# A change to a kernel

A Trainium2 kernel in raw Bass. Each change is traced through the code before it is run; then its result is given, and at the end why.

## The inputs

From the reference program:

~~~python
kernel_name = 'mk_adaln_ffn_d4_seqx_r8_fb1cd3'
~~~

The reference program's inputs, by name, type and shape:

~~~text
x: float32 [4, 256, 256]
fside_BxSxS_0: float32 [4, 256, 256]
cond_512: float32 [4, 64]
L0_cond_w: float32 [256]
L0_cond_u: float32 [256]
L0_ffn_w_gate: float32 [1024, 256]
L0_ffn_w_up: float32 [1024, 256]
L0_ffn_w_down: float32 [256, 1024]
L1_cond_w: float32 [256]
L1_cond_u: float32 [256]
L1_ffn_rw1: float32 [256, 128]
L1_ffn_rw2: float32 [128, 8]
L1_ffn_w1: float32 [8, 256, 1024]
L1_ffn_b1: float32 [8, 1024]
L1_ffn_w2: float32 [8, 1024, 256]
L1_ffn_b2: float32 [8, 256]
L2_cond_w: float32 [256]
L2_cond_u: float32 [256]
L2_ffn_wq_gate: int32 [704, 256]
L2_ffn_s_gate: float32 [704]
L2_ffn_wq_up: int32 [704, 256]
L2_ffn_s_up: float32 [704]
L2_ffn_wq_down: int32 [256, 704]
L2_ffn_s_down: float32 [256]
L3_cond_w: float32 [256]
L3_cond_u: float32 [256]
L3_ffn_ln_w: float32 [256]
L3_ffn_ln_b: float32 [256]
L3_ffn_W1: float32 [1024, 256]
L3_ffn_b1: float32 [1024]
L3_ffn_W2: float32 [256, 1024]
L3_ffn_b2: float32 [256]
~~~

## The kernel

This version passes the check below. Parts that the changes do not touch are left out, as marked.

~~~python
from contextlib import ExitStack
import concourse.bass as bass
from concourse import mybir
P = 128
ALU = mybir.AluOpType
ACT = mybir.ActivationFunctionType
F32 = mybir.dt.float32
BF16 = mybir.dt.bfloat16
I32 = mybir.dt.int32
I16 = mybir.dt.int16
U32 = mybir.dt.uint32
AX = mybir.AxisListType
MAGIC = 1.5 * 2.0 ** 23
def bass_adaln_ffn_stack(nc: bass.Bass, A, out: bass.AP):
    B, S, C = A["x_bsc"].shape[0], 256, 256
    NT = B * S
    T = NT // P
    KC = C // P
# ... lines 19 to 21 left out
    E = A["moe_w1"].shape[0]
    HI = A["moe_w1"].shape[2]
    IC = HI // P
# ... lines 25 to 29 left out
    RING = 3
    TILES = (2 * NT + E) // P + E
    with ExitStack() as ctx:
        def sb(name, shape, dt=F32):
            return ctx.enter_context(nc.sbuf_tensor(name, shape, dt))
# ... lines 35 to 41 left out
        y1 = sb("y1", [P, T, C])
# ... lines 43 to 46 left out
        ratio = sb("ratio", [P, 2, KC, NT])
        yT = sb("yT", [P, KC, NT])
        big = sb("big", [P, 16384])
        small = sb("small", [P, 1200])
        wu = sb("wu", [P, 2, L, KC])
        ew = sb("ew", [P, L, KC])
        cond = sb("cond", [P, B, A["cond"].shape[1]])
        tf = sb("tf", [P, 4, B])
        identf = sb("identf", [P, P])
        identb = sb("identb", [P, P], BF16)
        pick = sb("pick", [P, P], BF16)
        onesf = sb("onesf", [P, P])
        magic = sb("magic", [P, 2])
        w3T = sb("w3T", [P, 2, KC * H3], BF16)
        ps = [ctx.enter_context(nc.psum_tensor(f"bank{i}", [P, 512], F32)) for i in range(8)]
        wgu = big[:, 0:4096].rearrange("p (m k h) -> p m k h", m=2, k=KC)
        wd = big[:, 4096:6144].rearrange("p (c n) -> p c n", c=HC0)
        wgu_t = big[:, 6144:8192].bitcast(BF16).rearrange("p (m k h) -> p m k h", m=2, k=KC)
        wd_t = big[:, 8192:9216].bitcast(BF16).rearrange("p (c n) -> p c n", c=HC0)
        z = big[:, 9216:13312].rearrange("p (t h) -> p t h", t=4)
        q0T = big[:, 13312:14336].bitcast(BF16).rearrange("p (k t) -> p k t", k=KC)
        q2T = [big[:, w:w + 512].bitcast(BF16).rearrange("p (c t) -> p c t", c=HC0) for w in (14336, 14848)]
        squares = yT[:, 1, 0:512].bitcast(BF16)
        POOL_SUMS = (5, 6, 7)
        den = [df, nf]
        y0t = ratio[:, 0].rearrange("p k t -> p (k t)").rearrange("p (t c) -> p t c", t=T)
        rt1 = ratio[:, 1].rearrange("p k t -> p (k t)").rearrange("p (t c) -> p t c", t=T)
        dc = [w3T[:, k].bitcast(F32) for k in range(2)]
        r0 = [big[:, 13312:14336], big[:, 14336:15360], yT[:, 0], yT[:, 0]]
        swept = [(df, db, nf, nb), (yT[:, 0], yT[:, 1], big[:, 11264:12288], big[:, 12288:13312])]
        swept += [swept[0], swept[0]]
# ... lines 78 to 87 stand in the diff
        qd = scr[:, 3072:4608].rearrange("p (c n) -> p c n", c=HC2)
        sdrow = scr[:, 4608:4864]
        lnw = scr[:, 4864:5120]
        brf = scr[:, 5120:6400]
        lnb = scr[:, 6400:6656]
        br = scr[:, 6656:7296].bitcast(BF16)
        G = T // 2
        h2T = [big[:, 1536 * j:1536 * (j + 1)].rearrange("p (c t) -> p c t", c=HC2) for j in range(2)]
        silu2 = [big[:, 3072 + 256 * j:3328 + 256 * j] for j in range(3)]
        y3 = [big[:, 3840 + 512 * j:4352 + 512 * j] for j in range(2)]
        res = big[:, 4864:5888].bitcast(BF16).rearrange("p (t c) -> p t c", t=T)
        xh = big[:, 5888:6400].rearrange("p (t c) -> p t c", t=2)
        hb = big[:, 6400:6656].bitcast(BF16).rearrange("p (t c) -> p t c", t=2)
        hq = [big[:, 6656 + 256 * j:6912 + 256 * j].bitcast(BF16).rearrange("p (t c) -> p t c", t=2) for j in range(2)]
        hqT = [big[:, 7168 + 256 * j:7424 + 256 * j].bitcast(BF16).rearrange("p (k t) -> p k t", k=KC) for j in range(2)]
        a3 = [big[:, 7680 + 512 * j:8192 + 512 * j].bitcast(BF16) for j in range(2)]
        gl3 = [big[:, 8704 + 512 * j:9216 + 512 * j].bitcast(BF16) for j in range(2)]
        m3 = big[:, 9728:10752]
        q3 = [big[:, 10752 + 512 * j:11264 + 512 * j].bitcast(BF16) for j in range(2)]
        q3T = [big[:, 11776 + 512 * j:12288 + 512 * j].bitcast(BF16).rearrange("p (c t) -> p c t", c=HC3) for j in range(2)]
        ob = [big[:, 12800 + 128 * j:12928 + 128 * j].bitcast(BF16) for j in range(2)]
        ob2 = big[:, 13056:13184].bitcast(BF16)
        b1t = big[:, 13312:13824].bitcast(BF16)
# ... lines 111 to 122 left out
        rw1 = sb("rw1", [P, KC, P])
        rw2 = sb("rw2", [P, E])
        cb = sb("cb", [2 * E, C])
        xg = sb("xg", [P, 3, C])
        ygT = sb("ygT", [P, 2, KC, P])
        nident = ygT[:, 0, 0]
        yo = sb("yo", [P, 2, C])
        squares0 = [xg[:, j // 2].bitcast(BF16)[:, (j % 2) * C:(j % 2 + 1) * C] for j in range(6)] + \
                   [yo[:, 0].bitcast(BF16)[:, j * C:(j + 1) * C] for j in range(2)]
        zeros = sb("zeros", [P, C])
        tri = sb("tri", [P, P])
        XG = nc.dram_tensor("slot_rows", (TILES * P, C), F32, kind="Internal").ap()
        YG = nc.dram_tensor("slot_outputs", (TILES * P, C), F32, kind="Internal").ap()
# ... lines 136 to 145 left out
        rmax = small[:, 640:648]
        rsum = small[:, 648:656]
        gc = small[:, 656:784].rearrange("p (t m e) -> p t m e", t=T, m=2)
        tmp64 = small[:, 784:848].rearrange("p (t e) -> p t e", t=T)
        rt = sb("rt", [P, 6, T * E])
# ... lines 151 to 156 stand in the diff
        iota_t = sb("iota_t", [P, TILES])
        tcmp = sb("tcmp", [P, TILES, E])
        ex3 = small[:, 864:1120].rearrange("p (k n) -> p k n", k=4)
        ex_w = [ex3, tcmp[:].rearrange("p t e -> p (t e)").rearrange("p (k n) -> p k n", k=3)]
        te_ = sb("te_", [P, 3, TILES])
        table = sb("table", [P, 2 * TILES + E], I32)
        crow = sb("crow", [P, E])
        crow_f = sb("crow_f", [P, 1])
        crow_i = sb("crow_i", [P, 1], U32)
        sgu = small[:, 848:860].rearrange("p (m c) -> p m c", m=2)
        st3 = small[:, 1120:1168].rearrange("p (t s) -> p t s", t=T)
        mv3 = small[:, 1168:1184].rearrange("p (t s) -> p t s", t=T)
# ... lines 169 to 175 stand in the diff
            stat_sq stat_max stat_tok pow_ready scale_ready q_magic q_tr qT_ready gu_ready
# ... lines 177 to 183 stand in the diff
        ld_yr = [sem(f"ld_yr_{i}") for i in range(T)]
        block = ctx.enter_context(nc.Block())
        turns = ["x0"]
        for p in range(G):
            turns += [(p, c) for c in range(HC2)]
            if p == 0:
                turns += ["x1", "x2"]
            elif p + 2 < G:
# ... lines 192 to 195 left out
        def freed(turn):
            n = turns.index(turn) - 3
            if n < 0:
                return None
            last = turns[n]
# ... lines 201 to 211 stand in the diff
            dve.wait_ge(s["down_ready"], i + 1 if i >= T - 2 else 2 * (i // 2) + 2)
            ve.scalar_tensor_tensor(x[:, i], down_bank(i), fx[:, 1, i:i + 1], x[:, i],
                                    ALU.mult, ALU.add).then_inc(s["x_l0"], 1)
        def transpose_w3(pe, te):
            pe.wait_ge(s["w3q"], 2)
            for b in range(4):
                bank = ps[b][:].bitcast(BF16)
                for j in range(8):
                    if b < 2:
                        src = w3q[:, 0, j * C + b * P:j * C + (b + 1) * P]
# ... lines 222 to 224 left out
                    ins = te.transpose(bank[:, j * P:(j + 1) * P], src, identb[:])
                ins.then_inc(s["w3t"], 1)
        @block.sync
        def _(sp):
            sp.dma_start(cond[:], A["cond"].unsqueeze(0).to_broadcast([P, B, A["cond"].shape[1]])).then_inc(s["ld_small"], 16)
            sp.dma_start(wu[:], A["wu_cols"]).then_inc(s["ld_small"], 16)
            kT = A["kT"].rearrange("(k p) t -> p k t", p=P)
            sp.dma_start(v[:, 0], kT[:, 0]).then_inc(s["ld_v"], 16)
            sp.dma_start(v[:, 1], kT[:, 1]).then_inc(s["ld_v1"], 16)
            for m, n in enumerate(("gateT", "upT")):
                sp.dma_start(wgu[:, m], A[n].rearrange("(k p) h -> p k h", p=P)).then_inc(s["ld_wgu"], 16)
            sp.dma_start(wd, A["downT"].rearrange("(c p) n -> p c n", p=P)).then_inc(s["ld_wd"], 16)
            sp.dma_start(x[:], A["x_bsc"].rearrange("b (s p) c -> p (b s) c", p=P)).then_inc(s["ld_x"], 16)
            sp.dma_start(rw1[:], A["rw1"].rearrange("(k p) n -> p k n", p=P)).then_inc(s["ld_router"], 16)
            sp.dma_start(rw2[:], A["rw2"]).then_inc(s["ld_router"], 16)
            sp.dma_start(cb[E:2 * E, :], A["moe_b2"]).then_inc(s["ld_b2"], 16)
            sp.dma_start(sgu, A["s_gu"]).then_inc(s["ld_sgu"], 16)
            sp.wait_ge(s["zeroed"], 1)
# ... lines 243 to 248 stand in the diff
                if e >= RING:
                    last = sp.value_load(table[0:1, 2 * TILES + e - RING:2 * TILES + e - RING + 1], min_val=1, max_val=TILES)
                    sp.wait_ge(s["ps2_ready"], last)
# ... lines 252 to 261 stand in the diff
                sp.dma_start(out_v[:, i], x[:, i]).then_inc(s["stored"], 16)
            sp.wait_ge(s["stored"], 16 * T)
        @block.gpsimd
        def _(pool):
            gp = nc.gpsimd
            steps = [0]
            def link(ins):
                steps[0] += 1
                ins.then_inc(s["pool_step"], 1)
                pool.wait_ge(s["pool_step"], steps[0])
            gp.memset(zeros[:], 0.0).then_inc(s["zeroed"], 1)
            gp.memset(tri[:], 1.0)
            gp.memset(reset, 1.0)
            gp.memset(identf[:], 0.0)
            gp.memset(nident, 0.0)
            gp.memset(onesf[:], 1.0)
            gp.memset(magic[:, 0:1], MAGIC)
            gp.memset(magic[:, 1:2], -MAGIC)
            gp.memset(pexp, -0.5)
            for w in (decay0[0], decay0[1], template):
# ... lines 282 to 287 stand in the diff
                             pattern=[[1, P]], channel_multiplier=-1)
            gp.memset(reset.rearrange("p (e t) -> p e t", t=T)[:, :, 0:1], 0.0).then_inc(s["iota_done"], 1)
            link(gp.affine_select(out=identf[:], in_=identf[:], compare_op=ALU.not_equal, fill=1.0, base=0,
                                  pattern=[[-1, P]], channel_multiplier=1))
            gp.affine_select(out=nident, in_=nident, compare_op=ALU.not_equal, fill=-1.0, base=0,
                             pattern=[[-1, P]], channel_multiplier=1)
            gp.tensor_copy(identb[:], identf[:]).then_inc(s["consts"], 1)
            def make_g(n):
                l, k = (n // KC) % 2, n % KC
                pool.wait_ge(s["euk_ready"], n + 1)
                link(gp.tensor_tensor(g[:, l, k], g[:, l, k], ek[:, k], ALU.subtract))
                if n == 5:
                    pool.wait_ge(s["gv_used"], 1)
                gp.tensor_tensor(gv, g[:, l, k], v[:, k], ALU.mult).then_inc(s["gv_ready"], 1)
                if n in POOL_SUMS:
                    pool.wait_ge(s["gv_ready"], n - 3)
            def sum_den(n):
                pool.wait_ge(s["scanned"], 2 * POOL_SUMS.index(n) + 1)
                link(gp.tensor_tensor(den[n % 2], den[n % 2], db[:], ALU.add))
                gp.tensor_tensor(den[n % 2], den[n % 2], g[:, (n // KC) % 2, n % KC], ALU.add).then_inc(s["den_sum"], 1)
            def sum_num(n):
                num = ratio[:, (n // KC) % 2, n % KC]
                pool.wait_ge(s["scanned"], 2 * POOL_SUMS.index(n) + 2)
                link(gp.tensor_tensor(num, num, nb[:], ALU.add))
                gp.tensor_tensor(num, num, gv, ALU.add).then_inc(s["num_sum"], 1)
            def power(i, src_sem, n, dst, src, dst_sem):
                pool.wait_ge(src_sem, n)
                gp.tensor_tensor(dst, src, pexp[:, 0:dst.shape[1]], ALU.pow).then_inc(dst_sem, 1)
# ... lines 316 to 322 left out
            for i in range(T):
                for k in range(2):
                    gp.indirect_dma_start(out=XG, out_offset=bass.IndirectOffsetOnAxis(ap=posi[:, k, i:i + 1], axis=0),
                                          in_=y1[:, i], in_offset=None).then_inc(s["scattered"], 16)
# ... lines 327 to 338 left out
            gp.tensor_copy(br[96:P], brf[96:P]).then_inc(s["br_ready"], 1)
            pool.wait_ge(s["br_ready"], 1)
            for m in range(2):
# ... lines 342 to 345 left out
                gp.tensor_tensor(w3q[:, m].rearrange("p (n j) -> p n j", j=32), w3v, half, ALU.subtract).then_inc(s["w3q"], 1)
            for b in range(2):
                pool.wait_ge(yg_stored[b], 16 * (TILES // 2))
            pool.wait_ge(s["crow_ready"], 1)
            pool.wait_ge(s["ratio_ready"], 4)
            gp.indirect_dma_start(out=cb[0:E, :], out_offset=None, in_=YG,
                                  in_offset=bass.IndirectOffsetOnAxis(ap=crow_i[0:E, :], axis=0)).then_inc(s["ld_cb"], 16)
# ... lines 353 to 360 left out
        def _(act):
            sc = nc.scalar
            steps = [0]
            def link(ins):
                steps[0] += 1
                ins.then_inc(s["act_step"], 1)
                act.wait_ge(s["act_step"], steps[0])
# ... lines 368 to 371 left out
            sc.activation(tf[:, 1], tf[:, 0], ACT.Exp).then_inc(s["tf_ready"], 1)
            def exp_k(k):
                act.wait_ge(s["ek_raw"], k + 1)
                sc.activation(ek[:, k], ek[:, k], ACT.Exp).then_inc(s["ek_ready"], 1)
            def euk(n):
                act.wait_ge(s["clamped"], n + 1)
                sc.activation(g[:, (n // KC) % 2, n % KC], g[:, (n // KC) % 2, n % KC], ACT.Exp).then_inc(s["euk_ready"], 1)
            def decay_of(n):
                if n >= 2:
                    act.wait_ge(s["swept"], 4 if n == 2 else 12)
                sc.activation(decay0[n], template, ACT.Copy, scale=ew[:, n // KC, n % KC:n % KC + 1]).then_inc(s["decay_ready"], 1)
            def invert(n):
# ... lines 384 to 388 left out
                sc.activation(r0[n], r0[n], ACT.Exp, scale=-1.0).then_inc(s["r0_ready"], 1)
            def ternary(m):
# ... lines 391 to 393 left out
                sc.activation(dst, src, ACT.Sign, bias=magic[:, 1:2]).then_inc(s["w_ternary"], 1)
# ... lines 395 to 397 left out
            for b in range(B):
                ins = sc.activation(decay[:, b * S + 1:(b + 1) * S], tf[:, 2, b:b + 1].to_broadcast([P, S - 1]), ACT.Copy,
                                    scale=ew[:, 0, 0:1])
# ... lines 401 to 418 left out
            for b in range(B):
                yb = y0t[:, 2 * b:2 * b + 2]
                sc.activation(yb, yb, ACT.Copy, scale=tf[:, 0, b:b + 1]).then_inc(s["sx_ready"], 1)
# ... lines 422 to 437 left out
            for i in range(T):
                sc.activation(y0t[:, i], y0t[:, i], ACT.Identity, bias=magic[:, 0:1],
                              scale=kq[:, i:i + 1]).then_inc(s["q_magic"], 1)
            decay_of(3)
            def silu(i):
                for h in range(2):
# ... lines 444 to 447 left out
                    sc.activation(silu0[:, n % 2], ps[6 - 2 * (n % 2)][:], ACT.Silu,
                                  scale=fx[:, 0, i:i + 1]).then_inc(s["silu_ready"], 1)
# ... lines 450 to 454 left out
            def offset(i):
                act.wait_ge(s["scale2"], i // 2 + 1)
                sc.activation(z[:, i % 4], z[:, i % 4], ACT.Identity, bias=magic[:, 0:1],
                              scale=kq[:, i:i + 1]).then_inc(s["q2_magic"], 1)
            def evict(i):
                for h in range(2):
# ... lines 461 to 463 left out
                    sc.activation(q2T[i % 2][:, 4 * h:4 * h + 4], ps[h][:].rearrange("p (c t) -> p c t", c=4),
                                  ACT.Identity, bias=magic[:, 1:2]).then_inc(s["q2T_ready"], 1)
# ... lines 466 to 486 left out
            sc.preload_act_table(ACT.Sigmoid)
            for i in range(T):
                act.wait_ge(s["x_l0"], i + 1)
                sc.activation(y1[:, i], x[:, i], ACT.Sigmoid).then_inc(s["sig1"], 1)
            for h in range(2):
                for k in range(KC):
                    act.wait_ge(s["y1_tr"], 2 * h + k + 1)
                    sc.activation(yT[:, k, h * 512:(h + 1) * 512], ps[4 + 2 * h + k][:], ACT.Copy).then_inc(s["yT_ready"], 1)
            for h in range(2):
                act.wait_ge(s["rh_ready"], h + 1)
                sc.activation(hrT[:, h * 512:(h + 1) * 512], ps[h][:], ACT.Gelu).then_inc(s["rh_gelu"], 1)
            act.wait_ge(s["lg_shift"], 1)
            sc.activation(pr, lg, ACT.Exp).then_inc(s["lg_exp"], 1)
            for n in range(4, 2 * L):
                euk(n)
            for h in range(2):
                act.wait_ge(s["gcT_tr"], h + 1)
                sc.activation(gcT[:, h * 512:(h + 1) * 512], ps[4 + h][0:2 * E, :], ACT.Copy).then_inc(s["gcT_ready"], 1)
# ... lines 505 to 510 stand in the diff
                    act.wait_ge(s["xt_ready"], j - 2)
                act.dma_start(xg[:, j % 3], XG[j * P:(j + 1) * P, :]).then_inc(ld_xg[j % 3], 16)
            def copy_xT(j):
                act.wait_ge(s["xt_ready"], j + 1)
# ... lines 515 to 525 stand in the diff
                act.wait_ge(s["gv_ready"], 4)
                act.dma_start(w3nat[0].rearrange("p (c k) -> p c k", c=HC3),
                              A["w3a"].rearrange("(p c) k -> p c k", c=HC3)).then_inc(s["ld_w3"], 16)
                act.dma_start(w3nat[1].rearrange("p (c k) -> p c k", c=KC),
                              A["w3b"].rearrange("(c p) k -> p c k", p=P)).then_inc(s["ld_w3"], 16)
            def load_l2():
                for m, n in enumerate(("q_gateT", "q_upT")):
                    act.dma_start(qgu[:, m].bitcast(I32), A[n].rearrange("(k p) h -> p k h", p=P)).then_inc(s["ld_l2"], 16)
                act.dma_start(qd.bitcast(I32), A["q_downT"].rearrange("(c p) n -> p c n", p=P)).then_inc(s["ld_l2"], 16)
            def load_rows():
                act.wait_ge(s["ratio_ready"], 4)
                for dst, n in ((sdrow, "s_down"), (lnw, "ln_w"), (lnb, "ln_b"), (brf[:, 0:H3], "b3a"), (brf[:, H3:H3 + C], "b3b")):
                    act.dma_start(dst, A[n].unsqueeze(0).to_broadcast([P, A[n].shape[0]])).then_inc(s["ld_l3rows"], 16)
            for j in range(TILES):
                if j == 15:
                    load_w3()
                elif j == 18:
# ... lines 543 to 559 stand in the diff
                sc.activation(w3T[:, 1, (b - 2) * 1024:(b - 1) * 1024], ps[b][:].bitcast(BF16), ACT.Copy).then_inc(s["w3_copy2"], 1)
            for b in range(2, 4):
                act.wait_ge(s["r3_tr"], b + 1)
                sc.activation(r3t[:, 2 * b:2 * b + 2].rearrange("p t c -> p (t c)"), ps[4 + b][:], ACT.Copy).then_inc(s["r3_copy2"], 1)
            def sigmoid_l2(p):
                act.wait_ge(s["xt2_tr"], p + 1)
                sc.activation(yT[:, :, 256 * p:256 * (p + 1)], bank_of(f"x{p}")[:].rearrange("p (k t) -> p k t", k=KC),
# ... lines 567 to 572 left out
            def silu_l2(p, c):
# ... lines 574 to 577 left out
                sc.activation(silu2[n % 3], bank_of((p, c))[:, 0:256], ACT.Silu,
                              scale=sgu[:, 0, c:c + 1]).then_inc(s["silu2_ready"], 1)
            def copy_hqT(p):
                act.wait_ge(s["hq3_tr"], p + 1)
                sc.activation(hqT[p % 2], ps[6][:].bitcast(BF16)[:, 0:512].rearrange("p (k t) -> p k t", k=KC),
                              ACT.Copy).then_inc(s["hq3T"], 1)
            def gelu_l3(i):
                for h in range(2):
                    n = 2 * i + h
                    act.wait_ge(s["u3_ready"], n + 1)
                    ins = sc.activation(a3[i % 2][:, h * 512:(h + 1) * 512], ps[4 + h][:], ACT.Copy)
# ... lines 589 to 593 left out
            def copy_q3T(i):
                act.wait_ge(s["q3_tr"], i + 1)
                if i >= 2:
                    act.wait_ge(s["d3_ready"], i - 1)
                sc.activation(q3T[i % 2], ps[6][:].bitcast(BF16).rearrange("p (c t) -> p c t", c=HC3),
                              ACT.Copy).then_inc(s["q3T_ready"], 1)
            def copy_ob(i):
                act.wait_ge(s["d3_ready"], i + 1)
                if i >= 2:
                    act.wait_ge(s["x_done"], i - 1)
                sc.activation(ob[i % 2], ps[7][:, 0:C], ACT.Copy).then_inc(s["ob_ready"], 1)
# ... lines 605 to 636 left out
        def _(dve):
            ve = nc.vector
            steps = [0]
            def link(ins):
                steps[0] += 1
                ins.then_inc(s["dve_step"], 1)
                dve.wait_ge(s["dve_step"], steps[0])
# ... lines 644 to 661 left out
            def sweep(n, of_den, back=None):
# ... lines 663 to 674 left out
                if not back:
                    ve.tensor_tensor_scan(fwd, decay0[n][:, 0:NT], src, 0.0, ALU.mult, ALU.add).then_inc(s["swept"], 1)
# ... lines 677 to 713 left out
            def scans(n, of_den):
# ... lines 715 to 722 left out
                ins = ve.tensor_tensor_scan(bwd[:, ::-1], decay[:, NT:0:-1], src[:, k, ::-1], 0.0, ALU.mult, ALU.add)
# ... lines 724 to 727 left out
            def sums(n):
                l, k = n // KC, n % KC
                num = ratio[:, l % 2, k]
                ve.tensor_tensor(den[n % 2], den[n % 2], db[:], ALU.add)
                link(ve.tensor_tensor(num, num, nb[:], ALU.add))
                dve.wait_ge(s["gv_ready"], n - 3)
                link(ve.tensor_tensor(den[n % 2], den[n % 2], g[:, l % 2, k], ALU.add))
                ve.tensor_scalar(den[n % 2], den[n % 2], 1e-8, None, ALU.max).then_inc(s["den_ready"], 1)
                ve.tensor_tensor(num, num, gv, ALU.add).then_inc(s["gv_used"], 1)
            def floor_den(n):
                dve.wait_ge(s["den_sum"], POOL_SUMS.index(n) + 1)
                ve.tensor_scalar(den[n % 2], den[n % 2], 1e-8, None, ALU.max).then_inc(s["den_ready"], 1)
            def finish_ratio(n, factor):
                l, k = n // KC, n % KC
                num = ratio[:, l % 2, k]
# ... lines 743 to 746 left out
                for b in range(B):
                    c = slice(b * S, (b + 1) * S)
                    ins = ve.scalar_tensor_tensor(num[:, c], den[n % 2][:, c], factor[:, b:b + 1], num[:, c],
                                                  ALU.mult, ALU.mult)
                ins.then_inc(s["ratio_ready"], 1)
                dve.wait_ge(s["ratio_ready"], n - 3)
            def newton_ratio(n):
                dve.wait_ge(s["inv_ready"], 1)
                d, r = den[n % 2], yT[:, 0]
                link(ve.tensor_tensor(d, d, r, ALU.mult))
                link(ve.scalar_tensor_tensor(d, d, 2.0, r, ALU.subtract, ALU.mult))
                finish_ratio(n, tf[:, 0])
            def ratio_step(n, step):
                if step < 2:
                    scans(n, step == 0)
                elif step == 3 or step == 4:
                    if step == 3:
# ... lines 764 to 766 left out
                    link(ve.reciprocal(den[n % 2][:, c], den[n % 2][:, c]))
                elif step == 5:
# ... lines 769 to 776 left out
            link(ve.tensor_scalar(wmean, ps[7][:, 0:3], 1.0 / (C * H0), 1e-5, ALU.mult, ALU.max))
# ... lines 778 to 796 left out
            ve.tensor_scalar(ss, ss, 1.0 / C, 1e-6, ALU.mult, ALU.add).then_inc(s["stat_tok"], 1)
# ... lines 798 to 899 left out
            ve.tensor_tensor(lg, l_ps, rmax.unsqueeze(2).to_broadcast([P, T, E]), ALU.subtract).then_inc(s["lg_shift"], 1)
# ... lines 901 to 906 left out
            for k in range(2):
                link(ve.tensor_reduce(top[:, k], pr, AX.X, ALU.max))
                link(ve.tensor_tensor(cand, pr, top[:, k].unsqueeze(2).to_broadcast([P, T, E]), ALU.is_equal))
                link(ve.scalar_tensor_tensor(cand, cand, -99.0, io_99, ALU.mult, ALU.add))
                link(ve.tensor_reduce(idx[:, k], cand, AX.X, ALU.min))
                link(ve.tensor_tensor(mask[:, :, k], io_e, idx[:, k].unsqueeze(2).to_broadcast([P, T, E]), ALU.is_equal))
# ... lines 913 to 917 left out
            cum_ps, tot_ps = ps[3][:, 0:T * E], ps[3][:, T * E:2 * T * E]
# ... lines 919 to 923 left out
            link(ve.tensor_tensor_scan(tend, onesf[:, 0:E], nti, 0.0, ALU.mult, ALU.add))
            link(ve.tensor_tensor(tbase, tend, nti, ALU.subtract))
            link(ve.tensor_scalar(tbase, tbase, float(P), None, ALU.mult))
            link(ve.scalar_tensor_tensor(slot, offs, 1.0, tbase.unsqueeze(2).to_broadcast([P, E, T]), ALU.add, ALU.add))
# ... lines 928 to 931 left out
            link(ve.tensor_tensor(tcmp[:], iota_t[:].unsqueeze(2).to_broadcast([P, TILES, E]),
                                  tend.unsqueeze(1).to_broadcast([P, TILES, E]), ALU.is_ge))
            link(ve.tensor_reduce(te_[:, 0], tcmp[:], AX.X, ALU.add))
            link(ve.tensor_scalar(te_[:, 0], te_[:, 0], float(E - 1), None, ALU.min))
            link(ve.tensor_scalar(te_[:, 1], te_[:, 0], float(RING), -float(RING), ALU.is_ge, ALU.mult))
            link(ve.tensor_scalar(te_[:, 2], te_[:, 0], 2.0 * RING, -float(RING), ALU.is_ge, ALU.mult))
# ... lines 938 to 944 stand in the diff
            ve.tensor_copy(crow_i[:], crow_f[:]).then_inc(s["crow_ready"], 1)
            gate, coef = gc[:, :, 1], gc[:, :, 0]
            ve.tensor_tensor(gate, mask[:, :, 0], top[:, 0].unsqueeze(2).to_broadcast([P, T, E]), ALU.mult)
            link(ve.tensor_tensor(tmp64, mask[:, :, 1], top[:, 1].unsqueeze(2).to_broadcast([P, T, E]), ALU.mult))
            link(ve.tensor_tensor(gate, gate, tmp64, ALU.add))
            link(ve.tensor_reduce(act_e, ps[3][:, 128:128 + 2 * T * E].rearrange("p (t k e) -> p k e t", t=T, k=2), AX.X, ALU.add))
            link(ve.tensor_scalar(act_e, act_e, 1.0, None, ALU.min))
            for k in range(2):
                link(ve.tensor_tensor(nmask[:, :, k], nmask[:, :, k], act_e[:, k].unsqueeze(1).to_broadcast([P, T, E]), ALU.mult))
                link(ve.tensor_tensor(nmask[:, :, k], nmask[:, :, k], top[:, k].unsqueeze(2).to_broadcast([P, T, E]), ALU.mult))
            link(ve.tensor_tensor(coef, nmask[:, :, 0], nmask[:, :, 1], ALU.add))
            ve.tensor_tensor(gate, gate, coef, ALU.add).then_inc(s["gate_ready"], 1)
            def block_scales(n=64, ex3=ex3):
                link(ve.tensor_scalar(ex3[:, 0, 0:n].bitcast(I32), ex3[:, 0, 0:n].bitcast(I32), 0x7F800000, None, ALU.bitwise_and))
# ... lines 959 to 974 stand in the diff
                    m = (j - 19) // 2
                    w3v = w3nat[m].rearrange("p (n j) -> p n j", j=32)
                    if j == 19:
                        dve.wait_ge(s["ld_w3"], 32)
# ... lines 979 to 981 left out
                    else:
                        ve.tensor_tensor(w3v, w3v, ex_w[m][:, 2].unsqueeze(2).to_broadcast([P, 64, 32]),
                                         ALU.min).then_inc(s["w3exp"], 1)
                elif j == 23:
                    dve.wait_ge(s["ld_l2"], 48)
                    ve.tensor_scalar(qgu, qgu.bitcast(I32), 128.0, None, ALU.subtract)
# ... lines 988 to 998 stand in the diff
            for b in range(2):
                dve.wait_ge(s["r3_tr"], b + 1)
                ve.tensor_copy(r3t[:, 2 * b:2 * b + 2].rearrange("p t c -> p (t c)"), ps[4 + b][:]).then_inc(s["r3_copy"], 1)
            dve.wait_ge(s["br_ready"], 1)
            ve.tensor_copy(b1t.rearrange("p (r i) -> p r i", r=HC3),
                           br[:, 0:H3].rearrange("p (i r) -> p r i", r=HC3)).then_inc(s["b1_ready"], 1)
            def pair(w, p):
                return w[:, 2 * p:2 * p + 2].rearrange("p t c -> p (t c)")
            def combine(p):
                dve.wait_ge(s["bias_ready"], p + 1)
                ve.tensor_tensor(pair(x, p), pair(x, p), ps[bias_banks[p]][:], ALU.add).then_inc(s["bias_added"], 1)
                for i in (2 * p, 2 * p + 1):
                    dve.wait_ge(ld_yr[i], 32)
                    dve.wait_ge(s["bias_added"], p + 1)
                    link(ve.scalar_tensor_tensor(x[:, i], yr[0][:, i], top[:, 0, i:i + 1], x[:, i], ALU.mult, ALU.add))
                    ve.scalar_tensor_tensor(x[:, i], yr[1][:, i], top[:, 1, i:i + 1], x[:, i], ALU.mult, ALU.add).then_inc(s["l1_done"], 1)
            def scale_y2T(p):
                dve.wait_ge(s["sig2"], p + 1)
                c = slice(256 * p, 256 * (p + 1))
                ve.tensor_tensor(yT[:, :, c], yT[:, :, c], ratio[:, 0, :, c], ALU.mult).then_inc(s["y2T_ready"], 1)
# ... lines 1019 to 1029 left out
            def norm_stats(p):
                dve.wait_ge(s["sig3"], p + 1)
                dve.wait_ge(s["r3_copy"], 2)
                dve.wait_ge(s["r3_copy2"], 2)
# ... lines 1034 to 1054 left out
            def norm_quant(p):
# ... lines 1056 to 1061 left out
                ve.tensor_tensor(hq[p % 2].rearrange("p t (n j) -> p (t n) j", j=32), xh3,
                                 ex3[:, 1, 0:16].unsqueeze(2).to_broadcast([P, 16, 32]), ALU.subtract).then_inc(s["hq3"], 1)
# ... lines 1064 to 1076 left out
            def gelu_quant(i):
# ... lines 1078 to 1083 left out
                if i >= 2:
                    dve.wait_ge(s["q3_tr"], i - 1)
                ve.tensor_tensor(q3[i % 2].rearrange("p (r i) -> p r i", r=HC3), t3,
                                 unit.unsqueeze(1).to_broadcast([P, HC3, P]), ALU.mult).then_inc(s["q3_ready"], 1)
                dve.wait_ge(s["q3_ready"], i + 1)
            def finish_tile(i):
                dve.wait_ge(s["ob_ready"], i + 1)
                link(ve.tensor_tensor(ob2, ob[i % 2], res[:, i], ALU.add))
                ve.tensor_tensor(x[:, i], x[:, i], ob2, ALU.add).then_inc(s["x_done"], 1)
                dve.wait_ge(s["x_done"], i + 1)
# ... lines 1094 to 1140 left out
        def _(pe):
            te = nc.tensor
            def add_up(bank, n, part, of_den, tiles):
# ... lines 1144 to 1153 left out
                for i in tiles:
                    at = i - tiles[0]
# ... lines 1156 to 1166 left out
            te.matmul(ps[7][:, 0:3], onesf[:], wsum, start=True, stop=True).then_inc(s["wabs_sum"], 1)
# ... lines 1168 to 1261 left out
            for h in range(2):
                pe.wait_ge(s["y1_ready"], 2 * h + 2)
                for k in range(KC):
                    for i in range(4):
                        ins = te.transpose(ps[4 + 2 * h + k][:, i * P:(i + 1) * P], y1[:, 4 * h + i, k * P:(k + 1) * P], identf[:])
                    ins.then_inc(s["y1_tr"], 1)
            for h in range(2):
                pe.wait_ge(s["yT_ready"], 2 * h + 2)
                for k in range(KC):
                    ins = te.matmul(ps[h][:], rw1[:, k], yT[:, k, h * 512:(h + 1) * 512], start=(k == 0), stop=(k == KC - 1))
                ins.then_inc(s["rh_ready"], 1)
            for i in range(T):
                pe.wait_ge(s["rh_gelu"], i // 4 + 1)
                ins = te.matmul(ps[2][:, i * E:(i + 1) * E], hrT[:, tile_cols(i)], rw2[:], start=True, stop=True)
            ins.then_inc(s["logits"], 1)
            pe.wait_ge(s["masks_ready"], 1)
            te.matmul(ps[3][:, 0:T * E], tri[:], msum, start=True, stop=True)
            te.matmul(ps[3][:, T * E:2 * T * E], onesf[:], msum, start=True, stop=True)
            te.matmul(ps[3][:, 128:128 + 2 * T * E], onesf[:], small[:, 320:448], start=True, stop=True).then_inc(s["cum_ready"], 1)
            pe.wait_ge(s["gate_ready"], 1)
            for i in range(T):
                ins = te.transpose(ps[4 + i // 4][0:2 * E, (i % 4) * P:(i % 4 + 1) * P],
                                   gc[:, i].rearrange("p m e -> p (m e)"), identf[:])
# ... lines 1285 to 1287 left out
            def x_transpose(j):
                pe.wait_ge(ld_xg[j % 3], 16 * (j // 3 + 1))
                if j >= 1:
                    pe.wait_ge(s["xt_copy"], j)
                for k in range(KC):
# ... lines 1293 to 1330 stand in the diff
            pe.wait_ge(s["ratio_ready"], 4)
            pe.wait_ge(s["yo_ready"], TILES)
            ratio_to_tokens(3, 4, s["r3_tr"])
            pe.wait_ge(s["w3_copy"], 2)
            pe.wait_ge(s["w3_copy2"], 2)
            pe.wait_ge(s["r3_copy"], 2)
            pe.wait_ge(s["r3_copy2"], 2)
            pe.wait_ge(s["ld_b2"], 16)
            pe.wait_ge(s["ld_cb"], 16)
            for i in range(T):
                ins = te.matmul(ps[bias_banks[i // 2]][:, (i % 2) * C:(i % 2 + 1) * C], gcT[:, tile_cols(i)], cb[:], start=True, stop=True)
                if i % 2:
                    ins.then_inc(s["bias_ready"], 1)
            def x_to_channels(p):
# ... lines 1345 to 1348 left out
                for k in range(KC):
                    for t in range(2):
                        ins = te.transpose(bank_of(f"x{p}")[:, k * 256 + t * P:k * 256 + (t + 1) * P],
                                           x[:, 2 * p + t, k * P:(k + 1) * P], identf[:])
# ... lines 1353 to 1374 left out
            def norm_to_channels(p):
                pe.wait_ge(s["hq3"], p + 1)
                if p >= 1:
                    pe.wait_ge(s["q3T_ready"], 2 * p - 1)
# ... lines 1379 to 1383 left out
            def up_l3(i):
                pe.wait_ge(s["hq3T"], i // 2 + 1)
                for h in range(2):
                    if i >= 1:
                        pe.wait_ge(s["a3_ready"], 2 * i - 1 + h)
                    elif h == 0:
                        pe.wait_ge(s["b1_ready"], 1)
# ... lines 1391 to 1393 left out
                    te.matmul(ps[4 + h][:], pick[:], b1t[:, h * 512:(h + 1) * 512], start=False, stop=True).then_inc(s["u3_ready"], 1)
            def turn_l3(i):
# ... lines 1396 to 1398 left out
                else:
                    pe.wait_ge(s["q3T_ready"], i)
                for c in range(HC3):
                    ins = te.transpose(ps[6][:].bitcast(BF16)[:, c * P:(c + 1) * P], q3[i % 2][:, c * P:(c + 1) * P], identb[:])
                ins.then_inc(s["q3_tr"], 1)
            def down_l3(i):
                pe.wait_ge(s["q3T_ready"], i + 1)
                if i >= 1:
                    pe.wait_ge(s["ob_ready"], i)
                else:
                    pe.wait_ge(s["bias_added"], G)
                for c in range(HC3):
                    te.matmul(ps[7][:, 0:C], q3T[i % 2][:, c], w3T[:, 1, c * C:(c + 1) * C], start=(c == 0), stop=False)
                te.matmul(ps[7][:, 0:C], pick[:], br[:, H3:H3 + C], start=False, stop=True).then_inc(s["d3_ready"], 1)
# ... lines 1413 to 1443 left out
def kernel(**inputs):
# ... lines 1445 to 1448 left out
    B, S, C = a["x"].shape
# ... lines 1450 to 1483 left out
    A = {n[3:]: nc.dram_tensor(n, w.shape, mybir.dt.from_np(w.dtype), kind="ExternalInput").ap()
# ... lines 1485 to 1489 left out
~~~

## The check

Each version is built for the chip and then run in the instruction-level simulator with its race detector on. The run must end, and the outputs must be finite and agree with the reference within bounds. A version can fail by a data race, a semaphore race, a deadlock, NaN or inf, wrong values, a read of memory that it has not written, or a refusal by the build. The simulator fills memory that was never written with NaN and refuses most reads of bytes that still belong to an earlier tile.

## Change 1, to the kernel above

~~~diff
--- before.py
+++ after.py
@@ -78,10 +78,13 @@
         gv0 = [gv, big[:, 15360:16384], gv, gv]
         decay0 = [decay, big[:, 9216:9216 + NT + 1], decay, decay]
         silu0 = big[:, 15360:16384].rearrange("p (b n) -> p b n", b=2)
-        W2_AT, B1_AT = KC * HI, KC * HI + IC * C
-        EW = B1_AT + HI
-        hT = yT[:].rearrange("p k t -> p (k t)")[:, 0:HI].rearrange("p (c t) -> p c t", c=IC)
-        h1 = yT[:].rearrange("p k t -> p (k t)")[:, HI:2 * HI]
+        W2_AT = KC * HI
+        EW = W2_AT + IC * C
+        hT = [yT[:, k].rearrange("p (c t) -> p c t", c=IC) for k in range(2)]
+        W1_AT = RING * EW + NT
+        b1r = big[0:E, W1_AT:W1_AT + HI]
+        b1s = big[:, W1_AT + W2_AT:W1_AT + W2_AT + IC * TILES].rearrange("p (c j) -> p c j", c=IC)
+        w1c = [w3T[:].rearrange("p m n -> p (m n)").bitcast(F32), big[:, W1_AT:W1_AT + W2_AT], y1[:].rearrange("p t c -> p (t c)")]
         gcT = big[0:2 * E, RING * EW:RING * EW + NT]
         yr = [y1[:], g[:, 0].rearrange("p k (a c) -> p (k a) c", c=C)]
         qgu = scr[:, 0:3072].rearrange("p (m k h) -> p m k h", m=2, k=KC)
@@ -151,6 +154,8 @@
         msum, incl, offs, slot, reset, ctiles = (rt[:, i] for i in range(6))
         posf = small[:, 96:112].rearrange("p (k t) -> p k t", k=2)
         posi = sb("posi", [P, 2, T], U32)
+        iota_p = sb("iota_p", [P, 1])
+        of_tile = sb("of_tile", [P, TILES])
         nti = small[:, 72:80]
         tend = small[:, 80:88]
         tbase = small[:, 88:96]
@@ -169,7 +174,7 @@
         pexp = small[:, 1184:1192]
         hrT = db
         NAMES = """zeroed zero_fill ld_sgu ld_v ld_small ld_w ld_w3 ld_cb y1_ready y1_tr cum_ready pos_ready
-            table_ready crow_ready scattered xt_ready xt_copy hb_ready h1_ready hT_tr hT_copy hT_copy2 ld_b2
+            table_ready crow_ready scattered xt_ready xt_copy h1_ready ld_b2
             yo_ready ld_v1 ld_wgu ld_wd ld_x ld_router ld_l2 ld_l3rows consts iota_done
             act_step dve_step pool_step tf_sum tf_ready tf2_ready decay_ready sx_ready ek_raw ek_ready ekv_ready clamped euk_ready
             den_ready den_sum num_sum scanned inv_ready gv_ready gv_used ratio_ready gv0_ready swept den_ps num_ps dc_ready n3_taken r0_ready num_used wabs wabs_sum wscale_ready w_ternary y0_ready
@@ -177,7 +182,7 @@
             silu_ready z_ready sq2 amax2 rms2_in rms2_pow scale2 q2_magic q2_tr q2T_ready
             down_ready x_l0 sig1 yT_ready rh_ready rh_gelu logits lg_shift lg_exp masks_ready             gate_ready gcT_tr gcT_ready ps1_ready ps2_ready bias_ready l1_done w3exp
             w3q w3t w3_copy l2_int xt2_tr sig2 y2T_ready gu2_ready silu2_ready h2_ready down2 x_l2             r3_tr r3_copy sig3 y3_ready var3 pow3 hq3 hq3_tr hq3T u3_ready a3_ready g3_ready q3_ready
-            q3_tr q3T_ready d3_ready ob_ready x_done stored w3_copy2 r3_copy2 bias_added br_ready b1_ready""".split()
+            q3_tr q3T_ready d3_ready ob_ready x_done stored w3_copy2 r3_copy2 bias_added br_ready b1_ready ld_b1 b1_turned b1s_ready w1_ready""".split()
         s = {n: sem(n) for n in NAMES}
         ld_xg = [sem(f"ld_xg_{i}") for i in range(3)]
         yg_stored = [sem(f"yg_stored_{i}") for i in range(2)]
@@ -201,11 +206,6 @@
             return ("sig2", int(last[1]) + 1) if isinstance(last, str) else ("h2_ready", HC2 * last[0] + last[1] + 1)
         def tile_cols(i):
             return slice(i * P, (i + 1) * P)
-        def copy_yo(dve, ve, j):
-            dve.wait_ge(s["ps2_ready"], j + 1)
-            if j >= 2:
-                dve.wait_ge(yg_stored[j % 2], 16 * (j // 2))
-            ve.tensor_copy(yo[:, j % 2], ps[7][:, 0:C]).then_inc(s["yo_ready"], 1)
         def down_bank(i):
             return ps[4][:, 0:C] if i == T - 1 else ps[2][:, (i % 2) * C:(i % 2 + 1) * C]
         def add_down(dve, ve, i):
@@ -243,6 +243,7 @@
             sp.dma_start(XG.rearrange("(n p) c -> p n c", p=P),
                          zeros[:].unsqueeze(1).to_broadcast([P, TILES, C])).then_inc(s["zero_fill"], 16)
             sp.wait_ge(s["x_l0"], T)
+            sp.dma_start(b1r, A["moe_b1"]).then_inc(s["ld_b1"], 16)
             for e in range(E):
                 if e == RING:
                     sp.wait_ge(s["table_ready"], 1)
@@ -252,10 +253,9 @@
                 at = (e % RING) * EW
                 sp.dma_start(big[:, at:at + W2_AT].rearrange("p (k i) -> p k i", k=KC),
                              A["moe_w1"][e].rearrange("(k p) i -> p k i", p=P)).then_inc(s["ld_w"], 16)
-                sp.dma_start(big[:, at + W2_AT:at + B1_AT].rearrange("p (c n) -> p c n", c=IC),
+                sp.dma_start(big[:, at + W2_AT:at + EW].rearrange("p (c n) -> p c n", c=IC),
                              A["moe_w2"][e].rearrange("(c p) n -> p c n", p=P)).then_inc(s["ld_w"], 16)
-                sp.dma_start(big[:, at + B1_AT:at + EW], A["moe_b1"][e:e + 1].to_broadcast([P, HI])).then_inc(s["ld_w"], 16)
-                sp.wait_ge(s["ld_w"], 48 * (e + 1))
+                sp.wait_ge(s["ld_w"], 32 * (e + 1))
             out_v = out.rearrange("b (s p) c -> p (b s) c", p=P)
             for i in range(T):
                 sp.wait_ge(s["x_done"], i + 1)
@@ -282,6 +282,8 @@
                 gp.memset(w[:, 0:NT + 1:S], 0.0)
             link(gp.iota(cand[:, 0, :].bitcast(I32), pattern=[[1, E]], base=0, channel_multiplier=0))
             gp.tensor_copy(iota_e, cand[:, 0, :].bitcast(I32))
+            link(gp.iota(crow_i[:].bitcast(I32), pattern=[[0, 1]], base=0, channel_multiplier=1))
+            gp.tensor_copy(iota_p[:], crow_i[:].bitcast(I32))
             link(gp.iota(table[:, 0:TILES], pattern=[[1, TILES]], base=0, channel_multiplier=0))
             gp.tensor_copy(iota_t[:], table[:, 0:TILES])
             gp.affine_select(out=tri[:], in_=tri[:], compare_op=ALU.is_gt, fill=0.0, base=0,
@@ -505,6 +507,9 @@
             act.wait_ge(s["den_ready"], 1)
             link(sc.activation(yT[:, 0], den[0], ACT.Ln))
             sc.activation(yT[:, 0], yT[:, 0], ACT.Exp, scale=-1.0).then_inc(s["inv_ready"], 1)
+            act.wait_ge(s["b1_turned"], 1)
+            sc.activation(b1s, ps[6][:, 0:IC * TILES].rearrange("p (c j) -> p c j", c=IC), ACT.Copy).then_inc(s["b1s_ready"], 1)
+            sc.preload_act_table(ACT.Gelu)
             act.wait_ge(s["scattered"], 16 * 2 * T)
             def load_xg(j):
                 if j >= 3:
@@ -515,11 +520,26 @@
                 if j >= 2:
                     act.wait_ge(s["ps1_ready"], 2 * (j - 1))
                 sc.activation(ygT[:, j % 2].rearrange("p k t -> p (k t)"), ps[0][:, 0:C], ACT.Copy).then_inc(s["xt_copy"], 1)
+            def gelu_tile(j):
+                if j >= 2:
+                    act.wait_ge(s["ps2_ready"], j - 1)
+                for c in range(IC):
+                    if c % 4 == 0:
+                        act.wait_ge(s["ps1_ready"], 2 * j + c // 4 + 1)
+                    ins = sc.activation(hT[j % 2][:, c], ps[1 + 2 * (j % 2) + c // 4][:, (c % 4) * P:(c % 4 + 1) * P], ACT.Gelu,
+                                        bias=b1s[:, c, j:j + 1])
+                    if c % 4 == 3:
+                        ins.then_inc(s["h1_ready"], 1)
             def store_yo(j):
+                act.wait_ge(s["ps2_ready"], j + 1)
+                if j >= 2:
+                    act.wait_ge(yg_stored[j % 2], 16 * (j // 2))
+                sc.activation(yo[:, j % 2], ps[5 + 2 * (j % 2)][:, 0:C], ACT.Copy).then_inc(s["yo_ready"], 1)
                 act.wait_ge(s["yo_ready"], j + 1)
                 act.dma_start(YG[j * P:(j + 1) * P, :], yo[:, j % 2]).then_inc(yg_stored[j % 2], 16)
             for j in range(3):
                 load_xg(j)
+            act.wait_ge(s["b1s_ready"], 1)
             copy_xT(0)
             def load_w3():
                 act.wait_ge(s["scanned"], 2 * len(POOL_SUMS))
@@ -543,17 +563,13 @@
                     load_rows()
                 elif j == 19:
                     load_l2()
+                gelu_tile(j)
                 if j + 1 < TILES:
                     copy_xT(j + 1)
-                for h in range(2):
-                    act.wait_ge(s["hb_ready"], 2 * j + h + 1)
-                    sc.activation(h1[:, h * 512:(h + 1) * 512], h1[:, h * 512:(h + 1) * 512], ACT.Gelu).then_inc(s["h1_ready"], 1)
                 if j + 3 < TILES:
                     load_xg(j + 3)
                 if j >= 1:
                     store_yo(j - 1)
-                act.wait_ge(s["hT_tr"], 2 * j + 1)
-                sc.activation(hT[:, 0:4], ps[5][:].rearrange("p (c t) -> p c t", c=4), ACT.Copy).then_inc(s["hT_copy"], 1)
             store_yo(TILES - 1)
             for b in range(2, 4):
                 act.wait_ge(s["w3t"], b + 1)
@@ -938,7 +954,8 @@
             link(ve.tensor_tensor(te_[:, 1], te_[:, 1], te_[:, 2], ALU.add))
             link(ve.tensor_tensor(te_[:, 1], te_[:, 1], te_[:, 0], ALU.add))
             ve.tensor_scalar(table[:, 0:TILES], te_[:, 1], float(EW), None, ALU.mult)
-            ve.tensor_scalar(table[:, TILES:2 * TILES], te_[:, 0], 48.0, 48.0, ALU.mult, ALU.add)
+            ve.tensor_scalar(table[:, TILES:2 * TILES], te_[:, 0], 32.0, 32.0, ALU.mult, ALU.add)
+            ve.tensor_scalar(of_tile[:], te_[:, 0], iota_p[:], None, ALU.is_equal)
             ve.tensor_copy(table[:, 2 * TILES:], tend).then_inc(s["table_ready"], 1)
             link(ve.tensor_tensor(crow[:], tbase, identf[:, 0:E], ALU.mult))
             link(ve.tensor_reduce(crow_f[:], crow[:], AX.X, ALU.add))
@@ -959,16 +976,27 @@
                 link(ve.tensor_scalar(ex3[:, 0, 0:n], ex3[:, 0, 0:n], 2.0 ** -120, None, ALU.max))
                 ve.tensor_scalar(ex3[:, 1, 0:n], ex3[:, 0, 0:n], MAGIC / 64.0, None, ALU.mult)
                 return ve.tensor_scalar(ex3[:, 2, 0:n], ex3[:, 0, 0:n], 127.0 / 64.0, None, ALU.mult)
+            def copy_w1(j):
+                at = dve.value_load(table[0:1, j:j + 1], min_val=0, max_val=(RING - 1) * EW)
+                landed = dve.value_load(table[0:1, TILES + j:TILES + j + 1], min_val=32, max_val=32 * E)
+                dve.wait_ge(s["ld_w"], landed)
+                if j >= 3:
+                    dve.wait_ge(s["ps1_ready"], 2 * (j - 3) + 2)
+                elif j == 1:
+                    dve.wait_ge(s["b1_turned"], 1)
+                elif j == 2:
+                    dve.wait_ge(s["scattered"], 16 * 2 * T)
+                ve.tensor_copy(w1c[j % 3], big[:, bass.ds(at, W2_AT)]).then_inc(s["w1_ready"], 1)
+            dve.wait_ge(s["table_ready"], 1)
+            copy_w1(0)
+            copy_w1(1)
             scans(4, True)
             scans(4, False)
             sums(4)
             newton_ratio(4)
             for j in range(TILES):
-                at = dve.value_load(table[0:1, j:j + 1], min_val=0, max_val=(RING - 1) * EW)
-                for h in range(2):
-                    dve.wait_ge(s["ps1_ready"], 2 * j + h + 1)
-                    ve.tensor_tensor(h1[:, h * 512:(h + 1) * 512], ps[1 + 2 * (j % 2) + h][:],
-                                     big[:, bass.ds(at + (B1_AT + h * 512), 512)], ALU.add).then_inc(s["hb_ready"], 1)
+                if j + 2 < TILES:
+                    copy_w1(j + 2)
                 if j < 18:
                     ratio_step(5 + j // 6, j % 6)
                 elif 19 <= j < 23:
@@ -988,11 +1016,6 @@
                     dve.wait_ge(s["ld_l3rows"], 16 * 5)
                     ve.scalar_tensor_tensor(qd, qd.bitcast(I32), 128.0, sdrow.unsqueeze(1).to_broadcast([P, HC2, C]),
                                             ALU.subtract, ALU.mult).then_inc(s["l2_int"], 1)
-                if j >= 1:
-                    copy_yo(dve, ve, j - 1)
-                dve.wait_ge(s["hT_tr"], 2 * j + 2)
-                ve.tensor_copy(hT[:, 4:8], ps[6][:].rearrange("p (c t) -> p c t", c=4)).then_inc(s["hT_copy2"], 1)
-            copy_yo(dve, ve, TILES - 1)
             for b in range(2):
                 dve.wait_ge(s["w3t"], b + 1)
                 ve.tensor_copy(w3T[:, 0, b * 1024:(b + 1) * 1024], ps[b][:].bitcast(BF16)).then_inc(s["w3_copy"], 1)
@@ -1293,38 +1316,36 @@
                     ins = te.transpose(ps[0][:, k * P:(k + 1) * P], xg[:, j % 3, k * P:(k + 1) * P], identf[:])
                 ins.then_inc(s["xt_ready"], 1)
             def down_tile(j, at):
-                pe.wait_ge(s["hT_copy"], j + 1)
-                pe.wait_ge(s["hT_copy2"], j + 1)
-                if j >= 1:
-                    pe.wait_ge(s["yo_ready"], j)
+                pe.wait_ge(s["h1_ready"], 2 * j + 2)
+                if j >= 2:
+                    pe.wait_ge(s["yo_ready"], j - 1)
                 for c in range(IC):
-                    ins = te.matmul(ps[7][:, 0:C], hT[:, c], big[:, bass.ds(at + (W2_AT + c * C), C)],
+                    ins = te.matmul(ps[5 + 2 * (j % 2)][:, 0:C], hT[j % 2][:, c], big[:, bass.ds(at + (W2_AT + c * C), C)],
                                     start=(c == 0), stop=(c == IC - 1))
                 ins.then_inc(s["ps2_ready"], 1)
+            pe.wait_ge(s["table_ready"], 1)
+            pe.wait_ge(s["ld_b1"], 16)
+            for c in range(IC):
+                ins = te.matmul(ps[6][:, c * TILES:(c + 1) * TILES], b1r[:, c * P:(c + 1) * P], of_tile[0:E, :], start=True, stop=True)
+            ins.then_inc(s["b1_turned"], 1)
             x_transpose(0)
-            pe.wait_ge(s["table_ready"], 1)
             before = None
             for j in range(TILES):
                 at = pe.value_load(table[0:1, j:j + 1], min_val=0, max_val=(RING - 1) * EW)
-                landed = pe.value_load(table[0:1, TILES + j:TILES + j + 1], min_val=48, max_val=48 * E)
-                pe.wait_ge(s["ld_w"], landed)
+                pe.wait_ge(s["w1_ready"], j + 1)
                 pe.wait_ge(s["xt_copy"], j + 1)
                 if j >= 2:
-                    pe.wait_ge(s["hb_ready"], 2 * (j - 1))
-                for h in range(2):
+                    pe.wait_ge(s["h1_ready"], 2 * (j - 1))
+                for c in range(IC):
                     for k in range(KC):
-                        ins = te.matmul(ps[1 + 2 * (j % 2) + h][:], ygT[:, j % 2, k],
-                                        big[:, bass.ds(at + (k * HI + h * 512), 512)], start=(k == 0), stop=(k == KC - 1))
-                    ins.then_inc(s["ps1_ready"], 1)
+                        ins = te.matmul(ps[1 + 2 * (j % 2) + c // 4][:, (c % 4) * P:(c % 4 + 1) * P],
+                                        w1c[j % 3][:, k * HI + c * P:k * HI + (c + 1) * P], ygT[:, j % 2, k], start=(k == 0), stop=(k == KC - 1))
+                    if c % 4 == 3:
+                        ins.then_inc(s["ps1_ready"], 1)
                 if j + 1 < TILES:
                     x_transpose(j + 1)
                 if j >= 1:
                     down_tile(j - 1, before)
-                for h in range(2):
-                    pe.wait_ge(s["h1_ready"], 2 * j + h + 1)
-                    for c in range(4 * h, 4 * h + 4):
-                        ins = te.transpose(ps[5 + h][:, (c % 4) * P:(c % 4 + 1) * P], h1[:, c * P:(c + 1) * P], identf[:])
-                    ins.then_inc(s["hT_tr"], 1)
                 before = at
             down_tile(TILES - 1, before)
             transpose_w3(pe, te)
~~~

### Trace

1. Hunks in the diff's order.
- Layout: `EW` drops the bias. New views `hT[0..1]` on `yT[:, k]`, `b1r`, `b1s`, and `w1c` on `w3T`, `big`, `y1`.
- New tensors `iota_p`, `of_tile`.
- Semaphores: `hb_ready hT_tr hT_copy hT_copy2` go; `ld_b1 b1_turned b1s_ready w1_ready` come.
- `copy_yo` leaves VectorE.
- SP: loads `b1r`; `ld_w` counts 32 per expert.
- Pool: iota into `crow_i`, copy to `iota_p`.
- ACT: `ps[6]` to `b1s`; `gelu_tile`; `store_yo` copies `ps[5]`/`ps[7]`.
- DVE: table step 32, `of_tile`, `copy_w1`.
- PE: bias matmuls into `ps[6]`; up matmuls with `w1c` stationary; down matmuls into `ps[5]`/`ps[7]`.

2. Numbers. T=8 (`rmax` has 8 columns), NT=1024, E=8 (`tmp64`), KC=2, HI=1024, IC=8, TILES=(2048+8)//128+8=24. W2_AT=2048, EW=4096, ring 0:12288, `gcT` 12288:13312. W1_AT=13312. `b1r` is 13312:14336 on partitions 0-7, `w1c[1]` is 13312:15360, `b1s` is 15360:15552, inside 16384. `w3T` is 2×2×1024 bf16 = 2048 fp32 and `y1` is 8×256 = 2048, both equal to W2_AT. The bias output is 192 columns, within one bank.

3. Does `w1c[1]` overwrite `b1r` before PE reads it? `copy_w1(1)` has `dve.wait_ge(s["b1_turned"], 1)`, incremented on the last bias matmul. The Trainium skill, TensorE: Matmul & The Clock Gate, states that matmuls complete in program order, so the earlier seven are covered. The `b1r` load follows `x_l0 >= T`, the gate that already protected the old ring 0:15360.

4. `w1c[2]` is `y1`. `copy_w1(2)` waits `scattered >= 256`, all 16 scatters. PE's transposes of `y1` precede the logits that DVE has consumed. The later gather into `yr[0]` comes after Pool's wait on both `yg_stored`, which follows the last down matmul.

5. `w1c[0]` is `w3T`. Its last copy is j=21; the reads by tile 21 end before `transpose_w3`, and the `w3T` writers wait `w3t`. For reuse, `copy_w1(3)` waits `ps1_ready >= 2`, the end of tile 0's up matmuls, and `copy_w1(23)` waits 42, the end of tile 20. Both match slot j%3.

6. Ring reuse and cycles. SP loads expert e after `ps2_ready >= tend[e-3]`. The last tile t of that expert was copied before `w1_ready`, then up(t), Gelu, down(t), so the overwrite is ordered. PE's W2 read is covered through `w1_ready`, since `copy_w1` waits `ld_w >= landed`. PE issues up(j) before down(j-1), so up(j) needing expert e must not need down(j-1). With `tend[e-3] = j` that happens only if two experts own no tile, and the old loop had that same order with its own wait on `ld_w`. The count `nti` is formed in omitted lines; 24 = 16+E tiles and `crow` point to at least one tile each. DVE blocked in `copy_w1(j+2)` has already issued copies up to j+1, enough for down(j).

7. `of_tile` is written before `tensor_copy(table[:, 2 * TILES:], tend).then_inc(s["table_ready"], 1)` and has no increment of its own. The table writes beside it have the same form, and PE waits `table_ready`. `iota_p` is written on Pool before the memset that raises `iota_done`, like `iota_e`. `crow_i` is rewritten by DVE much later.

8. PSUM. `ps[6]` was last read by the `yT` copies, which PE passed at `yT_ready`. Up tile j≥2 waits `h1_ready >= 2(j-1)`, the end of Gelu j-2 on the same banks 1-2 or 3-4. Gelu waits `ps1_ready >= 2j+1` and `2j+2` per bank. Four groups share a bank in disjoint columns and each finishes before the next `start`. `down_tile(0)` writes `ps[5]`; ACT's `gcT` copy out of `ps[5]` precedes Gelu 0 on ACT, and PE waits `h1_ready >= 2`. `down_tile(j)` waits `yo_ready >= j-1`, the copy of tile j-2 from its bank.

9. `hT[0]` is now the whole of `yT[:, 0]`, and Gelu writes it directly. Who else holds those bytes? ACT writes `sc.activation(yT[:, 0], yT[:, 0], ACT.Exp, scale=-1.0).then_inc(s["inv_ready"], 1)`. DVE reads them in `newton_ratio(4)`: `d, r = den[n % 2], yT[:, 0]`, then `tensor_tensor(d, d, r, ...)` and `scalar_tensor_tensor(d, d, 2.0, r, ...)`.

10. In the old code, `hT` also lay on `yT[:, 0]`, but ACT's copy into it waited `hT_tr`, which followed `h1_ready`, which followed `hb_ready`. DVE raised `hb_ready` inside the tile loop, after `newton_ratio(4)` and its `link` waits. That chain ordered the reads of `r` before the first overwrite. The change removes `hb_ready` and `hT_tr`.

11. What does `gelu_tile(0)` wait on now? For j=0 it has only `ps1_ready >= 1` and `>= 2`. Before it on ACT stand `b1_turned`, `scattered`, `b1s_ready`, and `xt_ready` in `copy_xT(0)`. PE's up(0) waits `w1_ready >= 1` and `xt_copy >= 1`. `w1_ready` reaches 1 from `copy_w1(0)`, which DVE issues before `scans(4, True)`, `sums(4)` and `newton_ratio(4)`. `b1_turned` depends on `table_ready` and `ld_b1`, both earlier still. `scattered` comes from Pool's scatters, which need the slot positions but nothing of `newton_ratio(4)`. The first DVE increment after `newton_ratio(4)` is `ratio_ready`, and ACT waits on it only in `load_rows` at about j=18. The first PE-side link is `w1_ready >= 3`, needed by up(2), which is too late for Gelu 0. The head of ACT's loop is partly omitted, but it holds the `j == 15` and `j == 18` branches, not j=0.

12. Finding: ACT's Gelu writes of tile 0 into `yT[:, 0]` and DVE's two reads of `r` in `newton_ratio(4)` both follow `inv_ready`, and nothing orders one against the other. The Trainium skill, Trainium Architecture — The Big Picture, states that engines run independently and synchronise only through semaphores. In time DVE may well finish first, because ACT still waits for the scatter and the `xg` load, but no semaphore establishes that.

13. Remaining places. `hT[1]` is `yT[:, 1]`, last read by the router matmuls long before. Gelu j≥2 waits `ps2_ready >= j-1`, the end of down(j-2). `yo` reuse waits `yg_stored` as before. Values: `b1s[p, c, j] = b1[expert(j), c*128+p]`, and the up result is hidden-by-token, which suits a per-partition bias and the down matmul's stationary operand. The register offset stays on a moving operand and on a DVE source, both legal uses in the passing version. `b1s` lies on `silu0`, an ACT-written, layer-0 buffer finished by `x_l0`.

14. Weighing. The build has legal operands and little growth, the counts agree and no cycle was found. The first fault is the unordered pair on `yT[:, 0]` between `gelu_tile(0)` and `newton_ratio(4)`. It is missing an edge on every schedule, so the race detector is expected to report it before any wrong ratio could show in the output.

Verdict before the run: it fails with a data race (chance of passing: 10 in 100).

### Result

The version failed with a data race.

~~~text
RaceCondition: Single-core race (core 0)
WRITE(yT) without proper synchronization with prior op READ(yT) which is DVE instruction #221, but this WRITE is only synchronized with DVE instructions through #218.
Prior Instruction I-1873 : DVE TensorScalarPtr wait:S[dve_step]>=86 out=[dt.float32@scr_set+2048:[[7360, 128], [1, 1024]]] in=[dt.float32@scr_set+2048:[[7360, 128], [1, 1024]], 2, dt.float32@yT_set:[[2048, 128], [1, 1024]]] op0=AluOpType.subtract reverse0=False op1=AluOpType.mult reverse1=False apply_transpose=False is_tensor_scalar_addr=False is_scalar_tensor_tensor=True is_tensor_tensor_scan=False negate_second_output=False  update:S[dve_step]++1
Current Instruction I-672 : ACT Activation wait:S[ps1_ready]>=1 out=[dt.float32@yT_set:[[2048, 128], [1, 128]]] in=[dt.float32@bank1_set:[[512, 128], [1, 128]], dt.float32@big_set+15360:[[16384, 128], [1, 1]], 1, 0] func=ActivationFunctionType.Gelu 
~~~

## Trying a fix

Step 12 found this pair: I-1873, DVE #221, is the subtract-and-multiply of `newton_ratio(4)` reading `yT[:, 0]`; I-672 is the first Gelu of tile 0, waiting only for `ps1_ready >= 1`. ACT knows DVE through #218. `ratio_ready >= 1` supplies the lost edge.

~~~diff
--- before.py
+++ after.py
@@ -524,4 +524,6 @@
                 if j >= 2:
                     act.wait_ge(s["ps2_ready"], j - 1)
+                elif j == 0:
+                    act.wait_ge(s["ratio_ready"], 1)
                 for c in range(IC):
                     if c % 4 == 0:
~~~

`finish_ratio(4)` raises `ratio_ready` to 1 after the linked reads of `r`, and its own wait orders later increments. The DVE work before it, `copy_w1(0)` and `copy_w1(1)` included, needs no Gelu of the tile loop in the printed lines, so no cycle appears. The old `hb_ready` chain imposed the same order. The remaining risk is another race that this one hid, perhaps against a left-out line. Chance of passing: 83 in 100.

The patched version passed the check.

The pass confirms that `ratio_ready >= 1` closes the conflict and that no other fault stops these inputs; the patched version was not run on a chip. It cures the fault with slightly more order than needed: `finish_ratio(4)`, which follows the linked reads of `r`, must finish its multiplies before Gelu 0 may start. That overlap is given up; all the change's layout and `w1c` copies stay. The try's claim that `copy_w1(1)` needs no Gelu rests, like step 6, on the left-out lines that form `nti`: if the two experts before that of tile 1 owned no tile and `tend[e-3]` were 1, its weights would be loaded only after `ps2_ready >= 1`, and so after Gelu 0.

## Why change 1 failed

The rule comes from the Trainium skill, Trainium Architecture — The Big Picture: engines run independently and are ordered only by semaphores. In the passing kernel the copy into `hT` stood behind `hT_tr`, `h1_ready` and `hb_ready`, and so behind `newton_ratio(4)`. A chip is exposed too: a Gelu landing first would put activations into `r` and spoil the ratio (not run).

The trace in hindsight. The forecast of a data race was right, and steps 9 to 12 decided it. Step 6 rested on the left-out lines that form `nti`, of which the message says nothing. Step 11 called the head of ACT's loop partly omitted, which is false: the listing and the diff together print it whole, with branches for `j == 15`, `j == 18` and `j == 19` only. Step 11 also put the increment of `ratio_ready` after `newton_ratio(4)`; `finish_ratio(4)` raises it inside that call, after both reads. Step 11 left `den_ready` out of ACT's earlier waits; it precedes both reads of `r`, so the finding stands. The patched version keeps `w1c`, the ring waits and `of_tile` unchanged, so its pass agrees with steps 3 to 8 in the simulator for these inputs.

To carry over. When a change removes a semaphore chain and lets an engine write an aliased buffer earlier, list every other name on those bytes and check that the waits before the new write still follow the last read and the last write of those bytes on every other engine.
